# A change to a kernel

A Trainium2 kernel in raw Bass. Each change is traced through the code before it is run; then its result is given, and at the end why.

## The inputs

The reference program's inputs, by name, type and shape:

~~~text
x: float32 [256, 1024]
src: int32 [8192]
dst: int32 [8192]
L0_gnn_W_hh: float32 [2048, 1024]
L0_gnn_b_hh: float32 [1024]
L0_gnn_W_oo: float32 [2048, 1024]
L0_gnn_b_oo: float32 [1024]
L0_gnn_W_ho: float32 [2048, 1024]
L0_gnn_b_ho: float32 [1024]
L0_gnn_W_a: float32 [1024, 1]
L0_gnn_b_a: float32 [1]
L0_gnn_W_hn: float32 [2048, 1024]
L0_gnn_b_hn: float32 [1024]
L0_gnn_W_on: float32 [2048, 1024]
L0_gnn_b_on: float32 [1024]
L1_gnn_W: float32 [1024, 1024]
L1_gnn_a: float32 [1, 2048]
~~~

## The kernel

This version passes the check below. Parts that the changes do not touch are left out, as marked.

~~~python
from contextlib import ExitStack
import concourse.bass as bass
from concourse import mybir
P = 128
N = 256
D = 1024
E = 8192
NH = 64
E_HH, E_OO = 128, 640
E_ST = E_HH + E_OO
E_HO = E - E_ST
JH = E_HO // P
JS = JH // 2
JO = E_OO // P
Q = 64
# ... lines 16 to 21 left out
KC = D // P
NS = 4
NB = 4
SLOPE, EPS_L1, EPS_LN = 0.1, 1e-5, 1e-5
# ... lines 26 to 34 left out
def gnn_two_layers(nc, x, src, dst, W_hh, b_hh, W_oo, b_oo, W_ho, b_ho, W_a, b_a, W_hn, b_hn, W_on, b_on,
                   L1_W, L1_a, out):
    ctx = ExitStack()
    with ctx:
        def sb(name, shape, dt=F32, stack=ctx):
            return stack.enter_context(nc.sbuf_tensor(name, shape, dt))
        def sem(name):
            return ctx.enter_context(nc.semaphore(name))
        x_nat = sb("x_nat", [P, 2, D])
        xT_hi = sb("xT_hi", [P, KC, N], F32R)
        xT_lo = sb("xT_lo", [P, KC, N], F32R)
# ... lines 46 to 48 left out
        lo_in_raw = sb("lo_in_raw", [P, NS, 2, D], F32R)
        W_hi = sb("W_hi", [P, NB, D], F32R)
        W_lo = sb("W_lo", [P, NB, D], F32R)
        wa_bc = sb("wa_bc", [P, D])
        bias_bc = sb("bias_bc", [P, 2, D])
# ... lines 54 to 58 left out
        irow = sb("irow", [P, N + 1])
# ... lines 60 to 62 left out
        ones_f = sb("ones_f", [P, P])
# ... lines 64 to 75 left out
        oh_dist = sb("oh_dist", [P, 2, 2, 2 * P], BF16)
        oh = sb("oh", [P, 2, 2, 2 * P], F32R)
        before_ends = ExitStack()
        cum = sb("cum", [P, NC, JH], F32, before_ends)
        before_ends.close()
        sc = sb("sc", [P, U, 3, Q])
        junk = sb("junk", [P, D], BF16)
# ... lines 83 to 88 stand in the diff
        ba_bc = sb("ba_bc", [P, 1])
        before_sums = ExitStack()
        place_no = sb("place_no", [P, P, JS], BF16, before_sums)
        cle = sb("cle", [P, NT, NC], BF16, before_sums)
        before_sums.close()
        S_log = sb("S_log", [P, 3, 2, N])
        S_cnt = sb("S_cnt", [P, 3, 2, N])
# ... lines 96 to 111 left out
        hh_x = sb("hh_x", [P, 2, KC, P], F32, before_halves)
        before_halves.close()
        x_both = sb("x_both", [P, KC, 2, 2, Q], F32R, regions)
        before_hi_01 = ExitStack()
        st_oh = sb("st_oh", [P, 2, 1 + JO, N], BF16, before_hi_01)
        st_scr = sb("st_scr", [P, 2, 3, N], BF16, before_hi_01)
# ... lines 118 to 146 left out
        PT = sb("PT", [P, 2, N], F32, last)
# ... lines 148 to 150 left out
        x1 = sb("x1", [P, 2, D], F32, last)
        h1 = sb("h1", [P, 2, D], F32, last)
        y1 = sb("y1", [P, 2, D], F32, last)
        y2 = sb("y2", [P, 2, D], F32, last)
# ... lines 155 to 159 left out
        hi_apart = [hi_01[:, 0, :], hi_01[:, 1, :], hi_2[:], hi_3[:]]
# ... lines 161 to 163 left out
        ps = ctx.enter_context(nc.psum_tensor("ps", [P, 4096], F32))
        G0, G1 = ps[:, 0:2048], ps[:, 2048:4096]
# ... lines 166 to 169 left out
        def bank(b):
            return ps[:, b * 512:(b + 1) * 512]
# ... lines 172 to 183 left out
        biases_in = sem("biases_in")
        w_in = [sem(f"w_in{i}") for i in range(NS)]
# ... lines 186 to 188 left out
        chunk_used = sem("chunk_used")
        pool_done = sem("pool_done")
        dve_done = sem("dve_done")
        setup_done = sem("setup_done")
        pe_step = sem("pe_step")
        act_step = sem("act_step")
        dve_step = sem("dve_step")
# ... lines 196 to 202 left out
        gathered = sem("gathered")
        reduced = sem("reduced")
        ends_made = sem("ends_made")
        scaled = sem("scaled")
        quarter_hi = sem("quarter_hi")
        scattered = sem("scattered")
        counted = sem("counted")
# ... lines 210 to 215 stand in the diff
        for k in range(0, KC, 2):
            stream += [("ho", W_ho, k), ("hh", W_hh, k)]
        stream += [("hh", W_hh, k) for k in range(KC, 2 * KC, 2)]
        stream += [("ho", W_ho, k) for k in range(KC, 2 * KC, 2)]
        update_order = [("hn", 0), ("on", 0), ("hn", 2), ("on", 2), ("hn", 4), ("on", 4), ("hn", 6), ("hn", 8), ("on", 6),
                        ("hn", 10), ("on", 8), ("hn", 12), ("on", 10), ("hn", 14), ("on", 12), ("on", 14)]
        stream += [(name, W_hn if name == "hn" else W_on, k) for name, k in update_order]
        stream += [("l1", L1_W, k) for k in range(0, KC, 2)]
        chunks = [(name, k + i) for name, _, k in stream for i in range(2)]
        END = {"ooA": 8, "ooB": 16, "hoA": 30, "hh": 40, "hoB": 48, "hn": 76, "upd": 80, "h1": 88}
        UX = END["hoB"] + 2 * NB
        def by_pool(n):
# ... lines 228 to 235 stand in the diff
            return [m for m in range(n + 1) if split(m) and not apart(m)]
# ... lines 237 to 256 stand in the diff
            return ACT_STAGES.index(s) + 1
        def dve_at(s):
            return DVE_STAGES.index(s) + 1
        block = ctx.enter_context(nc.Block())
        @block.sync
        def _(sp):
            def x_half(k):
                own = slice(k * D // 2, (k + 1) * D // 2)
                sp.dma_start(x_nat[:, :, own], x[:, own].rearrange("(h p) d -> p h d", p=P)).then_inc(x_in[k], 16)
            x_half(0)
            for n, (name, W, k) in enumerate(stream):
                if n >= NS:
                    last_of = 2 * (n - NS) + 1
                    if not split(last_of) or apart(last_of):
                        sp.wait_ge(chunk_used, last_of + 1)
                    else:
                        sp.wait_ge(lo_made, lo_count(last_of, False))
                    if lo_count(last_of, True):
                        sp.wait_ge(lo_pool, lo_count(last_of, True))
                sp.dma_start(W_raw[:, n % NS, :, :], W[k * P:(k + 2) * P, :].rearrange("(i p) d -> p i d", p=P)) \
                  .then_inc(w_in[n % NS], 16)
                if n == 0:
                    x_half(1)
                if n == NS - 1:
                    sp.dma_start(bias_bc[:, 1, :], b_oo.partition_broadcast(P)).then_inc(biases_in, 16)
                    sp.dma_start(wa_bc[:], W_a.rearrange("d o -> (d o)").partition_broadcast(P)).then_inc(consts_in, 16)
                    sp.dma_start(ba_bc[:], b_a.partition_broadcast(P)).then_inc(consts_in, 16)
                    for to, b in ((bias_bc[:, 0, :], b_hh), (b_ho_bc[:], b_ho)):
                        sp.dma_start(to, b.partition_broadcast(P)).then_inc(biases_in, 16)
# ... lines 286 to 292 stand in the diff
            mine = [0]
            def link(ins):
                mine[0] += 1
                ins.then_inc(pool_done, 1)
                pool.wait_ge(pool_done, mine[0])
            ga = nc.gpsimd
            exact = dict(allow_small_or_imprecise_dtypes=True)
            ga.memset(eps_ln[:], EPS_LN).then_inc(eps_made, 1)
            link(ga.memset(ident[:], 0.0))
            ga.affine_select(out=ident[:], in_=ident[:], compare_op=ALU.not_equal, fill=1.0, base=0, pattern=[[-1, P]],
                             channel_multiplier=1).then_inc(ident_made, 1)
            ga.iota(irow[:], pattern=[[1, N + 1]], base=0, channel_multiplier=0, **exact).then_inc(pool_done, 1)
            ga.memset(gate[:], 1.0).then_inc(pool_done, 1)
            ga.memset(tri[:], 1.0).then_inc(pool_done, 1)
            ga.memset(ones_b[:], 1.0).then_inc(pool_done, 1)
            ga.memset(ones_f[:], 1.0).then_inc(pool_done, 1)
            ga.memset(zero_b[:], 0.0).then_inc(pool_done, 1)
            pool.wait_ge(pool_done, 7)
            mine[0] = 7
            link(ga.affine_select(out=tri[:], in_=tri[:], compare_op=ALU.is_gt, fill=0.0, base=0,
                                  pattern=[[1, P]], channel_multiplier=-1))
            link(ga.memset(gate[:, :, 0:1], 0.0))
            for q in range(2):
                link(ga.iota(pcol[q * Q:(q + 1) * Q, 0:1], pattern=[[0, 1]], base=1, channel_multiplier=1, **exact))
            link(ga.tensor_scalar(pcol[:, 1:2], pcol[:, 0:1], -1.0, None, ALU.mult))
            ga.nop().then_inc(setup_done, 1)
# ... lines 319 to 322 left out
            def lows(a, b):
                for n in range(a, b):
                    if by_pool(n):
                        pool.wait_ge(hi_made, hi_count(n))
                        hi, lo = halves(n)
                        ga.tensor_tensor(lo, W_raw[:, n // 2 % NS, n % 2, :], hi.bitcast(F32), ALU.subtract) \
                          .then_inc(lo_pool, 1)
# ... lines 330 to 332 left out
            def add_targets(t):
                pool.wait_ge(sources_in[t - 1], 16)
                pool.indirect_dma_start(row_of(t), None, tab_dram[1], bass.IndirectOffsetOnAxis(st_col[:, 1, t:t + 1], 0),
                                        compute_op=ALU.add).then_inc(rows_in[t - 1], 16)
# ... lines 337 to 342 left out
            def ends(t):
# ... lines 344 to 346 left out
                link(ga.tensor_tensor(pair, irow[:, 1:Q + 1].unsqueeze(1).unsqueeze(1).broadcast_to([P, 2, 2, Q]),
                                      keys[:, t:t + 2, 0:2].unsqueeze(3).broadcast_to([P, 2, 2, Q]), ALU.subtract))
                ga.tensor_scalar(pair, pair, 0.0, None, ALU.is_equal).then_inc(ends_made, 1)
            pool.wait_ge(dve_step, dve_at("key_u8"))
            pool.dma_start(key_dram.rearrange("k t m -> t k m"), key_u8[:]).then_inc(keys_out, 16)
            pool.wait_ge(keys_out, 16)
            for a, b in ((0, 2), (2, NT)):
                if a:
                    pool.wait_ge(chunk_used, END["hh"])
# ... lines 356 to 358 left out
            for q in range(2):
                for i, part in enumerate((xT_hi, xT_lo) if q == 0 else (xT_lo, xT_hi)):
                    ga.tensor_copy(x_both[:, :, q, i, :], part[:, :, q * Q:(q + 1) * Q]).then_inc(both_made, 1)
            for t in range(0, NT, 2):
                ends(t)
                if t % 8 == 0 and 8 <= t <= 64:
                    lows(END["hoB"] + t // 8 - 1, END["hoB"] + t // 8)
            pool.wait_ge(gathered, NT)
            link(ga.memset(pick_f[:], 0.0))
# ... lines 368 to 373 stand in the diff
        def _(act):
            sa = nc.scalar
            for k, v in enumerate((src, dst)):
                act.dma_start(edges[:, k, :], v[E_ST:E].rearrange("(p j) -> p j", p=P)).then_inc(edges_in, 16)
            for k, v in enumerate((src, dst)):
                act.dma_start(st_col[:, k, 0:1], v[0:E_HH].rearrange("(p j) -> p j", p=P)).then_inc(indices_in, 16)
                act.dma_start(st_col[:, k, 1:], v[E_HH:E_ST].rearrange("(p j) -> p j", p=P)).then_inc(indices_in, 16)
            act.wait_ge(eps_made, 1)
            sa.copy(warm[:, 0:1], eps_ln[:])
            def high(n):
                act.wait_ge(w_in[n // 2 % NS], 16 * (n // 2 // NS + 1))
                if len(in_ring(n)) > NB and not apart(n):
                    act.wait_ge(chunk_used, in_ring(n)[-1 - NB] + 1)
                sa.copy(halves(n)[0], W_raw[:, n // 2 % NS, n % 2, :]).then_inc(hi_made, 1)
            def highs(a, b):
                for n in range(a + NB, min(b + NB, len(chunks))):
                    high(n)
            def x_high(k):
                act.wait_ge(pe_step, pe_at(f"xT{k}"))
                sa.copy(flat(xT_hi, 4 * k, 4 * k + 4), G0[:, k * D:(k + 1) * D]).then_inc(act_step, 1)
            def places(k):
                own = slice(k * Q, (k + 1) * Q)
                sa.copy(place_no[:, own, :], irow[:, own].unsqueeze(2).broadcast_to([P, Q, JS])).then_inc(places_made, 1)
            def static_distances(a, b):
                for t in range(a, b):
                    for k in range(2):
                        sa.activation(st_oh[:, k, t, :], irow[:, 0:N], ACT.Abs, bias=st_colf[:, k, t:t + 1], scale=-1.0) \
                          .then_inc(st_dist_made, 1)
            def static_onehots(k):
                act.wait_ge(st_dist_made, 2 * (1 + JO))
                sa.activation(st_oh[:, k, :, :], st_oh[:, k, :, :], ACT.Relu, bias=1.0, scale=-1.0).then_inc(st_oh_made, 1)
# ... lines 405 to 416 left out
            act.wait_ge(pe_step, pe_at("x_rowsT"))
            sa.copy(hh_x[:].rearrange("p k c n -> p (k c n)"), G0).then_inc(act_step, 1)
            high(10)
            high(11)
            act.wait_ge(dve_step, dve_at("ooA_out"))
# ... lines 422 to 434 left out
            act.wait_ge(chunk_used, END["ooB"])
            sa.copy(tabs[:, 1, :, :].rearrange("p h d -> p (h d)"), G0).then_inc(act_step, 1)
            act.wait_ge(act_step, act_at("ooB_out"))
# ... lines 438 to 440 left out
            def take(T, kind, b):
                sa.copy(T[:, kind, :, :].rearrange("p h n -> p (h n)"), bank(b)).then_inc(act_step, 1)
# ... lines 443 to 451 left out
            act.wait_ge(dve_step, dve_at("hoA_b"))
# ... lines 453 to 463 left out
            for k in range(2):
                act.dma_start(bias_bc[:, k, :], L1_a[0, k * D:(k + 1) * D].partition_broadcast(P)) \
                   .then_inc(biases_in, 16)
            act.wait_ge(pe_step, pe_at("hoB_0"))
            table_high(B_tab, G1, 0, 2)
            act.wait_ge(pe_step, pe_at("hoB_1"))
            table_high(B_tab, G1, 2, 4, 0, D // 2)
            act.wait_ge(chunk_used, END["hoB"])
            table_high(B_tab, G1, 2, 4, D // 2, D // 2)
            def distance(j):
                sa.activation(oh_dist[:, j % 2, :, :], key_rows[:, :, 2 * j * P:2 * (j + 1) * P], ACT.Abs,
                              bias=pcol[:, 1:2]).then_inc(dist_made, 1)
# ... lines 476 to 491 left out
            for j in range(1, NT // 2):
# ... lines 493 to 495 left out
                if j % 4 == 2 and END["hoB"] + j // 4 < UX:
                    high(END["hoB"] + j // 4)
# ... lines 498 to 503 left out
            for k, b in enumerate((b_hn, b_on)):
                act.dma_start(bn_rows[:, k, :], b.partition_broadcast(Q)).then_inc(biases_in, 16)
            act.wait_ge(scattered, 1 + JO + NT)
            for q in range(2):
                ins = sa.copy(S_cnt[q * Q:(q + 1) * Q, 2, :, :],
                              G0[0:Q, 0:D].rearrange("p (h q n) -> p q h n", h=2, n=N)[:, q, :, :])
            ins.then_inc(act_step, 1)
            act.wait_ge(pick_made, 1)
            sa.copy(pick[:], pick_f[:])
            act.wait_ge(biases_in, 112)
            sa.copy(bn_parts[:], bn_rows).then_inc(act_step, 1)
            high(UX)
            high(UX + 1)
            act.wait_ge(dve_step, dve_at("maxima"))
            for h in range(2):
                sa.activation(S_log[:, :, h, :], S_log[:, :, h, :], ACT.Exp, bias=small[:, h:h + 1]) \
                    .then_inc(act_step, 1)
            high(UX + 2)
            high(UX + 3)
            for s in range(2):
                act.wait_ge(pe_step, pe_at(f"zT{s}"))
                sa.copy(flat(zT_hi, 4 * s, 4 * s + 4), G0[:, 0:D]).then_inc(act_step, 1)
                act.wait_ge(act_step, act_at(f"zT{s}"))
                for q in range(2):
                    ins = sa.copy(z_both[:, 4 * s:4 * s + 4, q, q, :],
# ... lines 529 to 595 stand in the diff
            mine = [0]
            def link(ins):
                mine[0] += 1
                ins.then_inc(dve_done, 1)
                dve.wait_ge(dve_done, mine[0])
            said = [0]
            def stage(name):
                assert DVE_STAGES[said[0]] == name, name
                said[0] += 1
                v.nop().then_inc(dve_step, 1)
            def low(n):
                if not by_pool(n):
                    dve.wait_ge(hi_made, hi_count(n))
                    hi, lo = halves(n)
                    v.tensor_tensor(lo, W_raw[:, n // 2 % NS, n % 2, :], hi.bitcast(F32), ALU.subtract).then_inc(lo_made, 1)
            def lows(a, b):
                for n in range(a, b):
                    low(n)
            def x_low(k):
                own = (4 * k, 4 * k + 4)
                dve.wait_ge(act_step, act_at(f"xT{k}"))
                link(v.tensor_tensor(flat(xT_lo, *own), G0[:, k * D:(k + 1) * D], flat(xT_hi, *own).bitcast(F32),
                                     ALU.subtract))
# ... lines 619 to 623 left out
            def tile_values(s, k):
                cols = slice(s * JS, (s + 1) * JS)
                link(v.tensor_tensor(tile_val[:, :, k, :], tile_oh[:],
                                     val[:, k, cols].unsqueeze(2).broadcast_to([P, JS, NT]), ALU.mult))
# ... lines 628 to 653 left out
            dve.wait_ge(pe_step, pe_at("totals"))
# ... lines 655 to 680 left out
            dve.wait_ge(chunk_used, END["ooA"])
            dve.wait_ge(biases_in, 48)
# ... lines 683 to 710 left out
            dve.wait_ge(pe_step, pe_at("perm0"))
# ... lines 712 to 716 left out
            def oo_logit(t):
                dve.wait_ge(rows_in[t - 1], 16)
                link(v.scalar_tensor_tensor(junk[:], row_of(t), 0.0, wa_bc[:], ALU.max, ALU.mult,
                                            accum_out=st_logit[:, t:t + 1]))
            def hh_logit():
                acc = G0[:, 0:D]
                dve.wait_ge(chunk_used, END["hh"])
                link(v.tensor_tensor(acc, acc, bias_bc[:, 0, :], ALU.add))
                link(v.scalar_tensor_tensor(junk[:], acc, 0.0, wa_bc[:], ALU.max, ALU.mult,
                                            accum_out=st_logit[:, 0:1]))
# ... lines 727 to 733 left out
            def static_operands(t, nth):
                if nth >= 2:
                    dve.wait_ge(scattered, nth - 1)
# ... lines 737 to 767 left out
            dve.wait_ge(pe_step, pe_at("perm1"))
# ... lines 769 to 771 left out
            dve.wait_ge(pe_step, pe_at("keysT"))
# ... lines 773 to 776 left out
            dve.wait_ge(act_step, act_at("C_hh"))
# ... lines 778 to 781 left out
            dve.wait_ge(chunk_used, END["hoA"])
# ... lines 783 to 790 left out
            dve.wait_ge(act_step, act_at("C_oo"))
# ... lines 792 to 802 left out
            for kind, sums in ((1, "L_oo"), (0, "L_hh")):
                dve.wait_ge(act_step, act_at(sums))
# ... lines 805 to 812 left out
            def reduce_tile(t):
                acc = ps[:, (1 + t % NG) * D:(2 + t % NG) * D]
                dve.wait_ge(gathered, t + 1)
                v.scalar_tensor_tensor(acc, acc, 0.0, wa_bc[:], ALU.max, ALU.mult,
                                       accum_out=keys[:, t, 2:3]).then_inc(reduced, 1)
# ... lines 818 to 823 left out
            dve.wait_ge(act_step, act_at("counts"))
            mean_logits(2)
            link(v.tensor_reduce(small[:, 2:4], S_log[:, 2, :, :], AX, ALU.max))
            link(v.tensor_tensor(small[:, 2:4], small[:, 2:4], small[:, 44:46], ALU.max))
            link(v.tensor_scalar(small[:, 0:2], small[:, 2:4], -1.0, None, ALU.mult))
            stage("maxima")
            for h in range(2):
                dve.wait_ge(act_step, act_at(f"soft{h}"))
                link(v.tensor_tensor(S_log[:, :, h, :], S_log[:, :, h, :], S_cnt[:, :, h, :], ALU.mult))
                link(v.tensor_tensor(S_log[:, 0, h, :], S_log[:, 0, h, :], S_log[:, 1, h, :], ALU.add))
                link(v.scalar_tensor_tensor(S_log[:, 0, h, :], S_log[:, 0, h, :], 1.0, S_log[:, 2, h, :],
                                            ALU.mult, ALU.add, accum_out=small[:, 4 + h:5 + h]))
            link(v.tensor_scalar(small[:, 6:8], small[:, 4:6], 0.0, None, ALU.is_equal))
            link(v.tensor_tensor(small[:, 4:6], small[:, 4:6], small[:, 6:8], ALU.add))
            link(v.reciprocal(small[:, 6:8], small[:, 4:6]))
            for h in range(2):
                link(v.tensor_scalar(S_log[:, 0, h, :], S_log[:, 0, h, :], small[:, 6 + h:7 + h], None, ALU.mult))
            stage("P")
            dve.wait_ge(pe_step, pe_at("PT"))
            link(v.tensor_copy(PT[:].rearrange("p h n -> p (h n)"), bank(0)))
            stage("PT")
            lows(UX, UX + NB)
            dve.wait_ge(act_step, act_at("parts"))
            link(v.tensor_tensor(bn_parts[Q // 2:Q], bn_rows[Q // 2:Q], bn_parts[Q // 2:Q].bitcast(F32), ALU.subtract))
            stage("parts")
            for s in range(2):
                dve.wait_ge(act_step, act_at(f"zT{s}"))
                own = (4 * s, 4 * s + 4)
                link(v.tensor_tensor(flat(zT_lo, *own), G0[:, 0:D], flat(zT_hi, *own).bitcast(F32), ALU.subtract))
                for q in range(2):
                    of = (slice(None), slice(*own), slice(q * Q, (q + 1) * Q))
                    link(v.tensor_copy(z_both[:, slice(*own), q, 1 - q, :], zT_lo[of]))
                dve.wait_ge(act_step, act_at(f"both{s}"))
                stage(f"zT{s}")
# ... lines 858 to 864 stand in the diff
                                            accum_out=y_sums[rows_of, 0:1]))
# ... lines 866 to 912 stand in the diff
            for k in range(2):
                dot(1, k, 0, 512, dot_parts[:, 0, k:k + 1])
            dve.wait_ge(chunk_used, END["h1"])
            for k in range(2):
                dot(1, k, 512, D, dot_parts[:, 1, k:k + 1])
                link(v.tensor_tensor(dots[:, 1, k:k + 1], dot_parts[:, 0, k:k + 1], dot_parts[:, 1, k:k + 1], ALU.add))
# ... lines 919 to 936 stand in the diff
            def elu_and_add(h, a, b, exp, relu, total):
                own = slice(a, b)
                dve.wait_ge(act_step, act_at(exp))
                link(v.scalar_tensor_tensor(y2[:, h, own], y2[:, h, own], 1.0, x1[:, h, own], ALU.min, ALU.add))
                dve.wait_ge(act_step, act_at(relu))
                link(v.scalar_tensor_tensor(y1[:, h, own], y1[:, h, own], small[:, 6 + h:7 + h], y2[:, h, own],
                                            ALU.mult, ALU.add, accum_out=total))
            dve.wait_ge(x1_less_one, 1)
            elu_and_add(0, 0, D, "h_exp0", "h_relu0", y_sums[:, 0:1])
            mean(0, "mean2")
            elu_and_add(1, 0, 512, "h_exp1", "h_relu1", y_sums[:, 2:3])
# ... lines 948 to 960 stand in the diff
            mm = nc.tensor.matmul
            said = [0]
            def stage(ins, name):
                assert PE_STAGES[said[0]] == name, name
                said[0] += 1
                ins.then_inc(pe_step, 1)
# ... lines 967 to 969 left out
            def dense(a, b, acc, hi, lo, blocks, first, end):
                for n in range(a, b):
                    W1, W0 = split_chunk(n)
                    for m in range(blocks):
                        for x_part, W_parts in ((hi, (W1, W0)), (lo, (W1,))):
                            for f in range(0, D, 512):
                                for W in W_parts:
                                    ins = mm(acc[:, m * D + f:m * D + f + 512], x_part(n - first, m), W[:, f:f + 512],
                                             start=(n == first and x_part is hi and W is W1),
                                             stop=(n == end - 1 and x_part is lo))
                    ins.then_inc(chunk_used, 1)
            def x_dense(a, b, acc, first=None, end=None):
                dense(a, b, acc, lambda c, m: xT_hi[:, c, m * P:(m + 1) * P],
                      lambda c, m: xT_lo[:, c, m * P:(m + 1) * P], 2, a if first is None else first,
                      b if end is None else end)
            def last_of_hoB():
                for m, columns in ((0, (0, 512)), (1, (0,)), (1, (512,))):
                    for n in range(END["hh"] + NB, END["hoB"]):
                        W1, W0 = split_chunk(n)
                        c = n - END["hh"]
                        for part, Ws in ((xT_hi, (W1, W0)), (xT_lo, (W1,))):
# ... lines 991 to 994 left out
                        if columns == (512,):
                            ins.then_inc(chunk_used, 1)
# ... lines 997 to 1007 left out
            def hh_dense(a, b):
                for n in range(a, b):
                    row = chunks[n][1]
                    pe.wait_ge(w_in[n // 2 % NS], 16 * (n // 2 // NS + 1))
# ... lines 1012 to 1014 left out
                    ins.then_inc(chunk_used, 1)
# ... lines 1016 to 1018 left out
            def perm(s):
                pe.wait_ge(dve_step, dve_at(f"placed{s}"))
# ... lines 1021 to 1030 left out
            def scatter_static(t, nth):
                logits = bank(0 if t == 0 else 2)
                pe.wait_ge(st_made, nth + 1)
# ... lines 1034 to 1041 left out
            pe.wait_ge(dve_step, dve_at("xT0"))
            x_dense(0, 3, G1, 0, END["ooA"])
            pe.wait_ge(setup_done, 1)
            pe.wait_ge(dve_step, dve_at("tot"))
# ... lines 1046 to 1049 left out
            pe.wait_ge(dve_step, dve_at("totals"))
# ... lines 1051 to 1056 left out
            pe.wait_ge(act_step, act_at("hh_x"))
            x_dense(END["ooA"], END["ooB"], G0)
            pe.wait_ge(dve_step, dve_at("ooA_out"))
            hoA_dense(16, 18)
            pe.wait_ge(act_step, act_at("ooB_out"))
# ... lines 1062 to 1066 left out
            pe.wait_ge(dve_step, dve_at("keys"))
# ... lines 1068 to 1073 left out
            pe.wait_ge(dve_step, dve_at("key_u8"))
# ... lines 1075 to 1078 left out
            pe.wait_ge(dve_step, dve_at("hoA_lo"))
            hoB = (G1, END["hh"], END["hoB"])
            x_dense(END["hh"], END["hh"] + 1, *hoB)
            pe.wait_ge(act_step, act_at("C_hh"))
# ... lines 1083 to 1092 left out
            pe.wait_ge(act_step, act_at("L_hh"))
# ... lines 1094 to 1116 left out
            for t in range(NT):
                of_source, of_target, column, _ = load(t)
                if t == 0:
                    pe.wait_ge(dve_step, dve_at("hoB_lo"))
# ... lines 1121 to 1123 left out
            def update(a, b, parts=(0, 1)):
                for n in range(a, b):
# ... lines 1126 to 1146 left out
                    if 1 in parts:
                        ins.then_inc(chunk_used, 1)
            pe.wait_ge(both_made, 4)
            pe.wait_ge(reduced, NT - (NT - 1) % NG)
            update(END["hoB"], END["hoB"] + 2)
            for t in range(NT - LAG, NT):
                scatter(t, load(t + LAG)[2])
            update(END["hoB"] + 2, UX)
            pe.wait_ge(dve_step, dve_at("P"))
            for hs in range(2):
                for hd in range(2):
                    ins = nc.tensor.transpose(bank(0)[:, hs * N + hd * P:hs * N + (hd + 1) * P],
                                              S_log[:, 0, hd, hs * P:(hs + 1) * P], ident[:])
            stage(ins, "PT")
            pe.wait_ge(dve_step, dve_at("PT"))
            for s in range(2):
                if s == 1:
                    pe.wait_ge(dve_step, dve_at("zT0"))
                for c in range(4):
                    for hs in range(2):
                        d = 4 * s + c
                        ins = mm(G0[:, c * N:(c + 1) * N], x_nat[:, hs, d * P:(d + 1) * P], PT[:, hs, :],
                                 start=(hs == 0), stop=(hs == 1))
                stage(ins, f"zT{s}")
                update(UX + 2 * s, UX + 2 * s + 2)
                if s == 1:
                    pe.wait_ge(dve_step, dve_at("parts"))
                    for acc, k, columns in ((G0[:, D:2 * D], 0, slice(Q, Q + P)), (G1[:, 0:D], 1, slice(Q, Q + P)),
                                            (G1[:, D:2 * D], 1, slice(0, P))):
                        for f in range(0, D, 512):
                            mm(acc[:, f:f + 512], pick[:, columns], bn_parts[:, k, f:f + 512], start=False, stop=False,
                               skip_group_check=True)
            update(UX + 4, 70)
            pe.wait_ge(dve_step, dve_at("zT1"))
# ... lines 1181 to 1192 stand in the diff
                for part, Ws in ((xT_hi, (W1, W0)), (xT_lo, (W1,))):
                    for f in columns:
                        for W in Ws:
# ... lines 1196 to 1217 stand in the diff
            def hp(hs, n, hd):
                return mm(G1[:, hs * D + n * 512:hs * D + (n + 1) * 512], PT[:, hd, hs * P:(hs + 1) * P],
                          h1[:, hd, n * 512:(n + 1) * 512], start=(hd == 0), stop=(hd == 1))
# ... lines 1221 to 1234 stand in the diff
                stage(ins, f"hp{1 + n}")
_INS = ['x', 'src', 'dst', 'L0_gnn_W_hh', 'L0_gnn_b_hh', 'L0_gnn_W_oo', 'L0_gnn_b_oo', 'L0_gnn_W_ho', 'L0_gnn_b_ho',
        'L0_gnn_W_a', 'L0_gnn_b_a', 'L0_gnn_W_hn', 'L0_gnn_b_hn', 'L0_gnn_W_on', 'L0_gnn_b_on', 'L1_gnn_W', 'L1_gnn_a']
def kernel(**inputs):
    import numpy as _np
    import concourse.bacc as _bacc
    from concourse import mybir as _mybir
# ... lines 1242 to 1248 left out
    args.append(nc.dram_tensor("out_0_dram", (N, D), F32, kind="ExternalOutput").ap())
# ... lines 1250 to 1252 left out
~~~

## The check

Each version is built for the chip and then run in the instruction-level simulator with its race detector on. The run must end, and the outputs must be finite and agree with the reference within bounds. A version can fail by a data race, a semaphore race, a deadlock, NaN or inf, wrong values, a read of memory that it has not written, or a refusal by the build. The simulator fills memory that was never written with NaN and refuses most reads of bytes that still belong to an earlier tile.

## Change 1, to the kernel above

~~~diff
--- before.py
+++ after.py
@@ -83,6 +83,7 @@
         small = sb("small", [P, 64])
         dots, dot_parts = (small[:, k:k + 4].rearrange("p (h k) -> p h k", h=2) for k in (34, 38))
         y_sums, less_mean, squares, rstd = (small[:, k:k + 4] for k in (46, 50, 54, 58))
+        slopes = small[:, 14:16]
         eps_ln = sb("eps_ln", [P, 1])
         warm = sb("warm", [P, 2])
         deviations = sb("deviations", [P, 2])
@@ -210,6 +211,7 @@
         both_made = sem("both_made")
         pick_made = sem("pick_made")
         x1_less_one = sem("x1_less_one")
+        less_target = sem("less_target")
         squared = sem("squared")
         out_in = sem("out_in")
         stream = [("oo", W_oo, k) for k in range(0, 2 * KC, 2)]
@@ -228,8 +230,10 @@
             return END["hoB"] <= n < UX
         def split(n):
             return chunks[n][0] != "hh"
+        def late(n):
+            return n >= END["upd"]
         def apart(n):
-            return END["hoB"] + NB <= n < UX
+            return END["hoB"] + NB <= n < UX or END["upd"] <= n < END["upd"] + 2
         def hi_count(n):
             return sum(split(m) for m in range(n + 1))
         def in_ring(n):
@@ -237,20 +241,23 @@
         def ring(n):
             return (len(in_ring(n)) - 1) % NB
         def halves(n):
+            in_place = lo_in_raw[:, n // 2 % NS, n % 2, :]
+            if late(n):
+                return (hi_apart[2 + n - END["upd"]] if apart(n) else W_hi[:, ring(n), :]), in_place
             if apart(n):
-                return hi_apart[n - END["hoB"] - NB], lo_in_raw[:, n // 2 % NS, n % 2, :]
+                return hi_apart[n - END["hoB"] - NB], in_place
             return W_hi[:, ring(n), :], W_lo[:, ring(n), :]
         def lo_count(n, pool):
             return sum(split(m) and by_pool(m) == pool for m in range(n + 1))
         PE_STAGES = ["xT0", "xT1", "totals", "x_rowsT", "perm0", "perm1", "keysT", "hoB_0", "hoB_1", "PT", "zT0", "zT1", "q1",
-                     "x1T0", "x1T1", "h_0", "h_1", "albc", "hp0", "sums", "hp1", "hp2"]
+                     "x1T0a", "x1T0b", "x1T1", "h_0", "h_1", "albc", "sums", "hp0", "hp1", "hp2"]
         ACT_STAGES = ["xT0", "xT1", "hh_x", "ooB_out", "C_hh", "C_oo", "L_oo", "L_hh", "counts", "parts", "soft0", "soft1", "zT0", "both0", "zT1",
-                      "both1", "q0_low", "q1_low", "sd0", "x1T0", "sd1", "x1T1", "h1_0", "h1_1",
-                      "exp0", "exp1", "h_relu0", "h_exp0", "h_exp1", "h_relu1", "h_exp2", "h_relu2", "sd2", "sd3", "out3"]
+                      "both1", "q0_low", "q1_low", "sd0", "x1T0a", "sd1", "x1T0b", "x1T1", "h1_0", "h1_1a", "h1_1",
+                      "exp0", "exp1", "h_exp0", "h_relu0", "h_exp1", "h_relu1", "h_exp2", "h_relu2", "sd2"]
         DVE_STAGES = ["xT0", "xT1", "tot", "totals", "columns", "ooA_out", "placed0", "placed1", "keys", "key_u8", "hoA_b",
                       "hoA_lo", "hoB_lo", "maxima", "P", "PT", "parts", "zT0",
-                      "zT1", "mean0", "x1_0", "mean1", "x1T0", "x1_1", "x1T1", "dots0", "al", "dots1", "lr0", "lr1", "ET0", "ET1",
-                      "row_sums", "mean2", "mean3", "out0", "scale3", "out1"]
+                      "zT1", "mean0", "x1_0a", "mean1", "x1T0a", "x1_0b", "x1_1", "x1T0b", "x1T1", "dots0", "al", "dots1",
+                      "ET0", "ET1", "row_sums", "mean2", "mean3", "square2", "out0", "out1"]
         def pe_at(s):
             return PE_STAGES.index(s) + 1
         def act_at(s):
@@ -286,7 +293,7 @@
             sp.wait_ge(dve_step, dve_at("out0"))
             sp.dma_start(out[0:P, :], y2[:, 0, :]).then_inc(out_in, 16)
             sp.wait_ge(dve_step, dve_at("out1"))
-            sp.dma_start(out[P:N, 0:512], y2[:, 1, 0:512]).then_inc(out_in, 16)
+            sp.dma_start(out[P:P + Q, :], y2[0:Q, 1, :]).then_inc(out_in, 16)
             sp.wait_ge(out_in, 48)
         @block.gpsimd
         def _(pool):
@@ -368,6 +375,8 @@
             for r in (0, Q // 2):
                 link(ga.memset(pick_f[r:r + 1, 0:P], 1.0))
             ga.nop().then_inc(pick_made, 1)
+            pool.wait_ge(biases_in, 112)
+            ga.tensor_scalar(bias_bc[:, 1, :], bias_bc[:, 1, :], -1.0, None, ALU.mult).then_inc(less_target, 1)
             pool.wait_ge(pe_step, pe_at("x1T1"))
             ga.tensor_scalar(x1[:], x1[:], -1.0, None, ALU.add).then_inc(x1_less_one, 1)
         @block.scalar
@@ -529,67 +538,77 @@
                                   zT_hi[:, 4 * s:4 * s + 4, q * Q:(q + 1) * Q])
                 ins.then_inc(act_step, 1)
                 highs(UX + 2 * s, UX + 2 * s + 2)
-            highs(UX + 4, END["hn"])
+            highs(UX + 4, END["upd"] + 2 - NB)
             def deviation(h, waste):
                 sa.activation(waste, y1[:, h, :], ACT.Square, bias=less_mean[:, h:h + 1], accum_out=squares[:, h:h + 1]) \
                     .then_inc(squared, 1)
-            def root(h, nth):
+            def root(a, b, nth):
                 act.wait_ge(squared, nth)
-                sa.activation(deviations[:, h:h + 1], squares[:, h:h + 1], ACT.Sqrt, bias=eps_ln[:, 0:1], scale=1.0 / D) \
+                sa.activation(deviations[:, a:b], squares[:, a:b], ACT.Sqrt, bias=eps_ln[:, 0:1], scale=1.0 / D) \
                     .then_inc(act_step, 1)
             def warm_up(func, to):
                 sa.activation(warm[:, to:to + 1], eps_ln[:, 0:1], func)
-            def x1_high(h):
-                act.wait_ge(pe_step, pe_at(f"x1T{h}"))
-                sa.copy(xT_hi[:, :, h * P:(h + 1) * P], G0[:, h * D:(h + 1) * D].rearrange("p (c n) -> p c n", n=P)) \
-                    .then_inc(act_step, 1)
+            def x1_high(h, a, b, stage_of):
+                act.wait_ge(pe_step, pe_at(stage_of))
+                sa.copy(xT_hi[:, a:b, h * P:(h + 1) * P],
+                        G0[:, h * D + a * P:h * D + b * P].rearrange("p (c n) -> p c n", n=P)).then_inc(act_step, 1)
             warm_up(ACT.Sqrt, 0)
             act.wait_ge(chunk_used, END["hn"])
             sa.copy(y2[0:Q, 0, :], G0[Q:P, D:2 * D]).then_inc(act_step, 1)
             act.wait_ge(pe_step, pe_at("q1"))
             sa.copy(y2[Q:P, 0, :], G1[0:Q, 0:D]).then_inc(act_step, 1)
-            highs(END["hn"], END["hn"] + 2)
+            high(END["upd"] + 2)
+            high(END["upd"] + 3)
             act.wait_ge(dve_step, dve_at("mean0"))
             deviation(0, x1[:, 0, :])
-            root(0, 1)
-            highs(END["hn"] + 2, END["upd"])
-            x1_high(0)
+            root(0, 1, 1)
+            high(END["upd"] + 4)
+            x1_high(0, 0, KC // 2, "x1T0a")
             act.wait_ge(dve_step, dve_at("mean1"))
             deviation(1, x1[:, 1, :])
-            root(1, 2)
-            x1_high(1)
-            highs(END["upd"], END["h1"])
+            root(1, 2, 2)
+            high(END["upd"] + 5)
+            x1_high(0, KC // 2, KC, "x1T0b")
+            x1_high(1, 0, KC, "x1T1")
+            high(END["upd"] + 6)
+            high(END["upd"] + 7)
             warm_up(ACT.Exp, 1)
-            for h in range(2):
-                act.wait_ge(dve_step, dve_at(f"dots{h}"))
-                sa.copy(h1[:, h, :], G1[:, h * D:(h + 1) * D]).then_inc(act_step, 1)
-            for h in range(2):
-                act.wait_ge(dve_step, dve_at(f"lr{h}"))
-                sa.activation(PT[:, h, :], PT[:, h, :], ACT.Exp, scale=-1.0).then_inc(act_step, 1)
+            def h_copy(h, a, b):
+                sa.copy(h1[:, h, a:b], G1[:, h * D + a:h * D + b]).then_inc(act_step, 1)
+            def powers(h):
+                sa.activation(PT[:, h, :], G0[:, 0:N], ACT.Exp, bias=dots[:, h, 1:2], scale=-1.0)
+                sa.activation(y2[:, 1, h * N:(h + 1) * N], G0[:, 0:N], ACT.Exp, bias=slopes[:, h:h + 1], scale=-SLOPE) \
+                    .then_inc(act_step, 1)
+            act.wait_ge(pe_step, pe_at("h_0"))
+            h_copy(0, 0, D)
+            act.wait_ge(pe_step, pe_at("h_1"))
+            h_copy(1, 0, 512)
+            act.wait_ge(chunk_used, END["h1"])
+            h_copy(1, 512, D)
+            act.wait_ge(pe_step, pe_at("albc"))
+            powers(0)
+            act.wait_ge(dve_step, dve_at("dots1"))
+            powers(1)
             def positive(h, a, b):
                 sa.activation(y1[:, h, a:b], G1[:, h * D + a:h * D + b], ACT.Relu).then_inc(act_step, 1)
             def exponential(h, a, b):
                 sa.activation(y2[:, h, a:b], G1[:, h * D + a:h * D + b], ACT.Exp, scale=small[:, 6 + h:7 + h]) \
                     .then_inc(act_step, 1)
             act.wait_ge(pe_step, pe_at("hp0"))
-            positive(0, 0, D)
             act.wait_ge(dve_step, dve_at("row_sums"))
             exponential(0, 0, D)
+            positive(0, 0, D)
             for part, (a, b) in ((1, (0, 512)), (2, (512, D))):
                 act.wait_ge(pe_step, pe_at(f"hp{part}"))
                 exponential(1, a, b)
                 positive(1, a, b)
-            act.wait_ge(dve_step, dve_at("mean2"))
-            deviation(0, h1[:, 0, :])
-            root(0, 3)
+            warm_up(ACT.Sqrt, 0)
             act.wait_ge(dve_step, dve_at("mean3"))
             deviation(1, h1[:, 1, :])
-            root(1, 4)
-            act.wait_ge(dve_step, dve_at("scale3"))
-            sa.activation(y2[:, 1, 512:D], y1[:, 1, 512:D], ACT.Identity, bias=small[:, 10:11], scale=rstd[:, 1:2]) \
-                .then_inc(act_step, 1)
-            act.wait_ge(act_step, act_at("out3"))
-            act.dma_start(out[P:N, 512:D], y2[:, 1, 512:D]).then_inc(out_in, 16)
+            act.wait_ge(dve_step, dve_at("square2"))
+            root(0, 2, 3)
+            act.wait_ge(dve_step, dve_at("out1"))
+            act.dma_start(out[P + Q:N, :], y2[Q:P, 1, :]).then_inc(out_in, 16)
         @block.vector
         def _(dve):
             v = nc.vector
@@ -858,7 +877,7 @@
                 lows(UX + NB + 2 * s, UX + NB + 2 * s + 2)
             link(v.tensor_tensor(S_cnt[:, 0, :, :], S_cnt[:, 0, :, :], S_cnt[:, 1, :, :], ALU.add))
             link(v.tensor_tensor(S_cnt[:, 0, :, :], S_cnt[:, 0, :, :], S_cnt[:, 2, :, :], ALU.add))
-            lows(UX + NB + 4, END["upd"])
+            lows(UX + NB + 4, END["upd"] + 2)
             def merge(acc, part, rows_of):
                 link(v.tensor_tensor(acc, acc, part, ALU.add))
                 link(v.scalar_tensor_tensor(y1[rows_of, 0, :], acc, 0.0, x_nat[rows_of, 0, :], ALU.max, ALU.add,
@@ -866,47 +885,53 @@
             def mean(h, name):
                 link(v.tensor_scalar(less_mean[:, h:h + 1], y_sums[:, h:h + 1], -1.0 / D, None, ALU.mult))
                 stage(name)
-            def inverse(h, deviation):
-                dve.wait_ge(act_step, act_at(deviation))
-                link(v.reciprocal(rstd[:, h:h + 1], deviations[:, h:h + 1]))
+            def inverse(a, b, name):
+                dve.wait_ge(act_step, act_at(name))
+                link(v.reciprocal(rstd[:, a:b], deviations[:, a:b]))
             def normalise(dest, part, h):
                 link(v.tensor_scalar(dest, part, less_mean[:, h:h + 1], rstd[:, h:h + 1], ALU.add, ALU.mult))
-            def x1_low(h):
-                dve.wait_ge(act_step, act_at(f"x1T{h}"))
+            def x1_low(h, a, b, name):
+                dve.wait_ge(act_step, act_at(name))
                 own = slice(h * P, (h + 1) * P)
-                link(v.tensor_tensor(xT_lo[:, :, own], G0[:, h * D:(h + 1) * D].rearrange("p (c n) -> p c n", n=P),
-                                     xT_hi[:, :, own].bitcast(F32), ALU.subtract))
-                stage(f"x1T{h}")
+                link(v.tensor_tensor(xT_lo[:, a:b, own],
+                                     G0[:, h * D + a * P:h * D + b * P].rearrange("p (c n) -> p c n", n=P),
+                                     xT_hi[:, a:b, own].bitcast(F32), ALU.subtract))
+                stage(name)
             dve.wait_ge(act_step, act_at("q0_low"))
             merge(G0[0:Q, D:2 * D], y2[0:Q, 0, :], slice(0, Q))
             dve.wait_ge(act_step, act_at("q1_low"))
             merge(G1[Q:P, 0:D], y2[Q:P, 0, :], slice(Q, P))
             mean(0, "mean0")
-            low(END["upd"])
-            inverse(0, "sd0")
-            normalise(x1[:, 0, :], y1[:, 0, :], 0)
-            stage("x1_0")
+            low(END["upd"] + 2)
+            inverse(0, 1, "sd0")
+            normalise(x1[:, 0, 0:512], y1[:, 0, 0:512], 0)
+            stage("x1_0a")
             dve.wait_ge(chunk_used, END["upd"])
             link(v.scalar_tensor_tensor(y1[:, 1, :], G1[:, D:2 * D], 0.0, x_nat[:, 1, :], ALU.max, ALU.add,
                                         accum_out=y_sums[:, 1:2]))
             mean(1, "mean1")
-            low(END["upd"] + 1)
-            x1_low(0)
-            inverse(1, "sd1")
+            x1_low(0, 0, KC // 2, "x1T0a")
+            low(END["upd"] + 3)
+            normalise(x1[:, 0, 512:D], y1[:, 0, 512:D], 0)
+            stage("x1_0b")
+            inverse(1, 2, "sd1")
             normalise(x1[:, 1, :], y1[:, 1, :], 1)
             stage("x1_1")
-            lows(END["upd"] + 2, END["upd"] + NB)
-            x1_low(1)
-            lows(END["upd"] + NB, END["h1"])
+            low(END["upd"] + 4)
+            x1_low(0, KC // 2, KC, "x1T0b")
+            low(END["upd"] + 5)
+            x1_low(1, 0, KC, "x1T1")
+            lows(END["upd"] + 6, END["h1"])
             def dot(h, k, a, b, total):
                 link(v.scalar_tensor_tensor(y1[:, h, a:b], G1[:, h * D + a:h * D + b], 1.0, bias_bc[:, k, a:b],
                                             ALU.mult, ALU.mult, accum_out=total))
             def source_dots(h):
                 link(v.tensor_scalar(y2[:, 0, h * P:(h + 1) * P], ident[:], dots[:, h, 0:1], None, ALU.mult))
-            dve.wait_ge(biases_in, 80)
+            dve.wait_ge(less_target, 1)
             dve.wait_ge(pe_step, pe_at("h_0"))
             for k in range(2):
                 dot(0, k, 0, D, dots[:, 0, k:k + 1])
+            link(v.tensor_scalar(slopes[:, 0:1], dots[:, 0, 1:2], SLOPE, None, ALU.mult))
             stage("dots0")
             source_dots(0)
             dve.wait_ge(pe_step, pe_at("h_1"))
@@ -919,18 +944,15 @@
                 if k == 0:
                     source_dots(1)
                     stage("al")
+            link(v.tensor_scalar(slopes[:, 1:2], dots[:, 1, 1:2], SLOPE, None, ALU.mult))
             stage("dots1")
-            dve.wait_ge(pe_step, pe_at("albc"))
-            for h in range(2):
-                link(v.tensor_scalar(PT[:, h, :], G0[:, 0:N], dots[:, h, 1:2], None, ALU.add))
-                link(v.scalar_tensor_tensor(PT[:, h, :], PT[:, h, :], SLOPE, PT[:, h, :], ALU.mult, ALU.max))
-                stage(f"lr{h}")
             for h in range(2):
                 dve.wait_ge(act_step, act_at(f"exp{h}"))
+                link(v.tensor_tensor(PT[:, h, :], PT[:, h, :], y2[:, 1, h * N:(h + 1) * N], ALU.min))
                 link(v.tensor_tensor(PT[:, h, :], PT[:, h, :], S_cnt[:, 0, h, :], ALU.mult))
                 stage(f"ET{h}")
             dve.wait_ge(pe_step, pe_at("sums"))
-            link(v.tensor_scalar(small[:, 4:6], G0[:, 512:1024].rearrange("p (h n) -> p h n", h=2)[:, :, 0],
+            link(v.tensor_scalar(small[:, 4:6], G0[:, 512:512 + 2 * 512].rearrange("p (h n) -> p h n", h=2)[:, :, 0],
                                  EPS_L1, None, ALU.add))
             link(v.reciprocal(small[:, 6:8], small[:, 4:6]))
             stage("row_sums")
@@ -948,13 +970,13 @@
             elu_and_add(1, 512, D, "h_exp2", "h_relu2", y_sums[:, 3:4])
             link(v.tensor_tensor(y_sums[:, 1:2], y_sums[:, 2:3], y_sums[:, 3:4], ALU.add))
             mean(1, "mean3")
-            inverse(0, "sd2")
+            link(v.scalar_tensor_tensor(h1[:, 0, :], y1[:, 0, :], less_mean[:, 0:1], y1[:, 0, :], ALU.add, ALU.mult,
+                                        accum_out=squares[:, 0:1]))
+            stage("square2")
+            inverse(0, 2, "sd2")
             normalise(y2[:, 0, :], y1[:, 0, :], 0)
             stage("out0")
-            inverse(1, "sd3")
-            link(v.tensor_scalar(small[:, 10:11], less_mean[:, 1:2], rstd[:, 1:2], None, ALU.mult))
-            stage("scale3")
-            normalise(y2[:, 1, 0:512], y1[:, 1, 0:512], 1)
+            normalise(y2[:, 1, :], y1[:, 1, :], 1)
             stage("out1")
         @block.tensor
         def _(pe):
@@ -1181,12 +1203,12 @@
             update(70, END["hn"])
             update(END["hn"], END["upd"], (0,))
             update(END["hn"], END["upd"], (1,))
-            def transpose_x1(h):
-                pe.wait_ge(dve_step, dve_at(f"x1_{h}"))
-                for c in range(KC):
+            def transpose_x1(h, a, b, ready, name):
+                pe.wait_ge(dve_step, dve_at(ready))
+                for c in range(a, b):
                     ins = nc.tensor.transpose(G0[:, h * D + c * P:h * D + (c + 1) * P], x1[:, h, c * P:(c + 1) * P],
                                               ident[:])
-                stage(ins, f"x1T{h}")
+                stage(ins, name)
             def h_chunk(n, m, columns):
                 W1, W0 = split_chunk(n)
                 c = n - END["upd"]
@@ -1196,22 +1218,27 @@
                             ins = mm(G1[:, m * D + f:m * D + f + 512], part[:, c, m * P:(m + 1) * P], W[:, f:f + 512],
                                      start=(c == 0 and part is xT_hi and W is W1), stop=(c == KC - 1 and part is xT_lo))
                 return ins
-            transpose_x1(0)
-            pe.wait_ge(dve_step, dve_at("x1T0"))
-            for n in range(END["upd"], END["upd"] + NB):
+            both = END["upd"] + 6
+            transpose_x1(0, 0, KC // 2, "x1_0a", "x1T0a")
+            pe.wait_ge(dve_step, dve_at("x1T0a"))
+            for n in range(END["upd"], both):
+                if n == END["upd"] + KC // 2:
+                    pe.wait_ge(dve_step, dve_at("x1T0b"))
                 h_chunk(n, 0, (0, 512))
                 if n == END["upd"] + 1:
-                    transpose_x1(1)
+                    transpose_x1(0, KC // 2, KC, "x1_0b", "x1T0b")
+                if n == END["upd"] + 2:
+                    transpose_x1(1, 0, KC, "x1_1", "x1T1")
             pe.wait_ge(dve_step, dve_at("x1T1"))
-            for n in range(END["upd"], END["upd"] + NB):
+            for n in range(END["upd"], both):
                 h_chunk(n, 1, (0, 512)).then_inc(chunk_used, 1)
-            for n in range(END["upd"] + NB, END["h1"]):
+            for n in range(both, END["h1"]):
                 ins = h_chunk(n, 0, (0, 512))
             stage(ins, "h_0")
-            for n in range(END["upd"] + NB, END["h1"]):
+            for n in range(both, END["h1"]):
                 ins = h_chunk(n, 1, (0,))
             stage(ins, "h_1")
-            for n in range(END["upd"] + NB, END["h1"]):
+            for n in range(both, END["h1"]):
                 h_chunk(n, 1, (512,)).then_inc(chunk_used, 1)
             pe.wait_ge(dve_step, dve_at("al"))
             stage(mm(G0[:, 0:N], ones_f[:], y2[:, 0, 0:N], start=True, stop=True), "albc")
@@ -1221,14 +1248,14 @@
             for hd in range(2):
                 pe.wait_ge(dve_step, dve_at(f"ET{hd}"))
                 pe.wait_ge(act_step, act_at("h1_1"))
+                for hs in range(2):
+                    ins = mm(bank(1 + hs)[:, 0:1], PT[:, hd, hs * P:(hs + 1) * P], ones_f[:, 0:1],
+                             start=(hd == 0), stop=(hd == 1))
+                if hd == 1:
+                    stage(ins, "sums")
                 for n in range(2):
                     ins = hp(0, n, hd)
             stage(ins, "hp0")
-            for hs in range(2):
-                for hd in range(2):
-                    ins = mm(G0[:, 512 + hs * N:512 + hs * N + 1], PT[:, hd, hs * P:(hs + 1) * P], ones_f[:, 0:1],
-                             start=(hd == 0), stop=(hd == 1))
-            stage(ins, "sums")
             for n in range(2):
                 for hd in range(2):
                     ins = hp(1, n, hd)
~~~

### Trace

1. Hunks in order.
- `slopes = small[:, 14:16]`; new semaphore `less_target`.
- `late`, `apart` and `halves`: chunks 80..87 keep the low half in `lo_in_raw`; 80 and 81 take their high half in `hi_apart[2]` and `hi_apart[3]`.
- The three stage lists are rewritten.
- SP and ACT each store half the rows of `y2[:, 1]`.
- Pool negates `bias_bc[:, 1, :]`.
- ACT: high order, split x1 copies, h1 copies without the dots wait, two exponentials per half, one root for both halves.
- DVE: low order, split normalise and x1_low, `ALU.min`, square on DVE.
- PE: split transposes, `both` = 86, row sums in `bank(1 + hs)`.

2. Ring counts. END["upd"] is 80 and UX is 56; apart is 52..55 plus 80, 81. `in_ring` therefore omits 80 and 81. For n = 82 the ring ends 76, 77, 78, 79, 82, so `in_ring(n)[-1 - NB] + 1` is 77. For 83 it is 78, for 84 it is 79, for 85 it is 80, for 86 it is 83 and for 87 it is 84. Each is the count after the PE used the chunk that held that W_hi slot.

3. ACT issue order of highs. `highs(UX + 4, END["upd"] + 2 - NB)` is `highs(60, 78)`, that is `range(64, 82)`. Then come 82, 83, 84, 85, 86, 87. The order is ascending with no gap, so `hi_count` on DVE stays valid.

4. Does high(80) overwrite hi_2 before the PE has read chunk 54? `not apart(n)` skips its wait. The preceding high(79) waits for chunk_used 75 + 1 = 76, and ACT is in order, so chunks 54 and 55 (count 56) are finished. Whether hi_2 and hi_3 share bytes with a tensor of `last` is in left-out lines.

5. Low halves in place: W_raw slot 40 % 4 = 0 for 80 and 81. DVE writes after `hi_made`, so ACT has read the raw bytes. SP's largest `last_of` is 2 * 39 + 1 = 79, so no load follows into the slots of 80..87. Closed.

6. Could the waits cycle?
- DVE `lows(64, 82)` needs high(81), which needs count 76, w_in of stream 40 (lo 73) and no later DVE stage.
- high(82..85) need at most 80, reached by `update(END["hn"], END["upd"], (1,))`.
- PE x1T0a needs x1_0a, which needs low(82) and sd0.
- ACT x1T0a follows high(84). DVE mean1, x1_low(a), low(83), x1_0b follow.
- PE reaches h_chunk(81, 0), then the second transpose; after h_chunk(82, 0) the third, which needs x1_1, hence sd1. ACT gives sd1 after mean1, before it waits for PE x1T0b.
- At n = 84 PE waits for DVE x1T0b, after low(84). h_chunk(85) needs low(85), issued before x1_low(1).
- high(86) needs 83, after h_chunk(82, 1), which needs x1T1; DVE reaches lows(86, 88) only after that stage.
No cycle appears.

7. Stage lists. DVE issues mean0, x1_0a, mean1, x1T0a, x1_0b, x1_1, x1T0b, x1T1, dots0, al, dots1, ET0, ET1, row_sums, mean2, mean3, square2, out0, out1, which matches. ACT issues sd0, x1T0a, sd1, x1T0b, x1T1, three h copies, exp0, exp1, then exp before relu for each part, then sd2; that matches. PE puts sums before hp0, as listed.

8. PSUM of the transposes: x1T0a fills bank 0, x1T0b bank 1, x1T1 banks 2 and 3. ACT and DVE read bank 0 while the PE writes bank 1 or G1. The q0 merge on banks 2 and 3 precedes mean0, hence x1_1. Columns and chunks of xT_hi and xT_lo written during matmuls are disjoint from those being read until the x1T0b and x1T1 waits.

9. Negated target. `biases_in` totals 16 + 32 + 32 + 32 = 112, so the Pool wait means every bias has landed, row 0 too. DVE waits `less_target`, raised by the Pool instruction itself. SP and ACT issue those DMAs without waiting on this Pool step. Both operands are SBUF, legal for GpSimd.

10. Attention arithmetic. With t negated, PT = exp(-(s + t)) and y2 = exp(-0.1(s + t)), since slopes is 0.1 times the negated dot. exp(-max(z, 0.1z)) is the minimum of the two, as `ALU.min` computes. slopes column 0 precedes dots0 and hence al and albc; column 1 precedes dots1, for which ACT waits. y2[:, 1, 0:512] does not meet y2[:, 0, 0:256], which the PE reads for albc.

11. Row sums. hd is now the outer loop, so two groups are open together. `bank(1 + hs)` gives banks 1 and 2, so one `start=True` cannot clear the other's written bits, a hazard the Trainium skill's PSUM page states per bank and quadrant. DVE reads G0 columns 512 and 1024, the first of each bank. Closed by that rearrange.

12. Concurrent reads: `h_copy(0, 0, D)` now waits only for pe h_0, as `dot(0, k, ...)` does. ACT and DVE may read banks 4 and 5 together; likewise bank 6 after h_1 and bank 7 after count 88. No bytes are written, so no value depends on order. The Trainium skill's PSUM page does say that two engines reading one bank and quadrant at once collide on silicon. Whether the race detector counts read against read is not settled by the code. It stays open as the main risk.

13. Writes after these reads: hp into G1 waits ET0 (DVE past the dots) and act h1_1 (copies done). `positive` and `exponential` follow hp0. y2[:, 1] is rewritten after row_sums, hence after both minima.

14. Tail. sum((y - m) * y) equals sum((y - m)^2), so squares[:, 0] is right. `squared` reaches 3 with deviation(1); root waits also for square2. h1[:, 0, :] as waste follows hp2 through h_exp2. out_in gets 16 three times, which is 48, and the rows P..P+Q and P+Q..N cover the half once.

15. Weighing: semaphore counts, rings, stages and values all close. The riskiest new access is ACT's h1 copy beside DVE's dots in the same G1 banks; being read against read, no data conflict follows, and the later writers are closed by `pe.wait_ge(act_step, act_at("h1_1"))` and the ET0 wait. Second is the unseen placement of hi_2 and hi_3. The forecast is a pass, with a bank conflict as the likeliest way to fail.

Verdict before the run: it passes the check (chance of passing: 68 in 100).

### Result

The version failed with a data race.

~~~text
PsumBankConflict: PSUM bank conflict (core 0): Activation READ(ps) and the earlier DVE READ(ps) both use PSUM bank 4, partitions 0-31, and nothing orders them: the earlier instruction is DVE instruction #295 and engine Activation is only synchronized with DVE instructions through #294.
Prior Instruction I-1802 : DVE TensorScalarPtr wait:S[pe_step]>=17 out=[dt.float32@y1_set:[[2048, 128], [1, 1024]], dt.float32@small_set+34:[[64, 128], [1, 1]]] in=[dt.float32@ps_set+2048:[[4096, 128], [1, 1024]], 1, dt.float32@bias_bc_set:[[2048, 128], [1, 1024]]] op0=AluOpType.mult reverse0=False op1=AluOpType.mult reverse1=False apply_transpose=False is_tensor_scalar_addr=False is_scalar_tensor_tensor=True is_tensor_tensor_scan=False negate_second_output=False  update:S[dve_done]++1
Current Instruction I-1103 : ACT TensorCopy wait:S[pe_step]>=17 out=[dt.float32@h1_set:[[2048, 128], [1, 1024]]] in=[dt.float32@ps_set+2048:[[4096, 128], [1, 1024]]]  update:S[act_step]++1
~~~

## Trying a fix

Step 12 found it: bank 4 is `G1[:, 0:512]`; I-1103 is `h_copy(0, 0, D)`, I-1802 a `dot(0, k, 0, D, ...)`, both released by `pe_step` 17, `h_0`. The copies from banks 6 and 7 have the same slip against `dot(1, ...)`; each needs a DVE stage.

~~~diff
--- before.py
+++ after.py
@@ -580,9 +580,9 @@
                 sa.activation(y2[:, 1, h * N:(h + 1) * N], G0[:, 0:N], ACT.Exp, bias=slopes[:, h:h + 1], scale=-SLOPE) \
                     .then_inc(act_step, 1)
-            act.wait_ge(pe_step, pe_at("h_0"))
+            act.wait_ge(dve_step, dve_at("dots0"))
             h_copy(0, 0, D)
-            act.wait_ge(pe_step, pe_at("h_1"))
+            act.wait_ge(dve_step, dve_at("al"))
             h_copy(1, 0, 512)
-            act.wait_ge(chunk_used, END["h1"])
+            act.wait_ge(dve_step, dve_at("dots1"))
             h_copy(1, 512, D)
             act.wait_ge(pe_step, pe_at("albc"))
~~~

`dots0` follows the reads of banks 4 and 5, `al` those of bank 6, `dots1` those of bank 7. DVE itself waited for `h_0`, `h_1` and count 88, so the PE writes stay ordered. None of these stages needs a later ACT step, so no cycle arises. Counts and stage lists are unchanged. What remains is a second fault hidden in the attention or the tail, or numbers outside the bounds; a pass is likely. Chance of passing: 84 in 100.

The patched version passed the check.

The run confirms that ordering the reads of banks 4 to 7 passes; not run on a chip. The patch cures the fault but adds more order than needed. `al` also follows a bank 7 dot and `source_dots(1)`, though `h_copy(1, 0, 512)` needs only the bank 6 dots. `h_copy(1, 512, D)` still stands before `powers(0)`, so `powers(0)` now waits for `dots1` too, and can no longer run beside the DVE's last bank 7 dot. The three waits were tried together only; no run tested any one of them by itself, and the message names only bank 4.

## Why change 1 failed

The deciding rule is on the Trainium skill's PSUM page: two engines may not access one bank and quadrant at once, reads against reads included. Before the change, `act.wait_ge(dve_step, dve_at(f"dots{h}"))` held each copy back until the DVE's dots were done.

A chip would be harmed where the reads overlap, which is likely since one increment releases both: the page measured ScalarE-read with VectorE-read raising `PSUM_COLLISION` and mostly wrong data.

The trace in hindsight. Step 12 found the exact place, but argued "No bytes are written, so no value depends on order", which is false by the page it cites, where colliding readers mostly get wrong data. It also left open "Whether the race detector counts read against read"; the page includes reads against reads, and the message shows that the detector counts them.

Step 15 repeated the error as "being read against read, no data conflict follows" and forecast a pass. Its closing lines, the `h1_1` and ET0 waits, order the later PE writers and put nothing between ACT's copy and the DVE's dots.

The printed diff sufficed: it deletes the `dots{h}` wait in front of the copies, while `dot` and `h_copy` read the same `G1` columns. Step 12 was also right that banks 6 and 7 had the same exposure; the patched version orders those too. The ring, load and bias counts recount correctly. Step 8 has one harmless slip: the PE writes nothing while bank 0 is read for `x1T0a`, since `pe.wait_ge(dve_step, dve_at("x1T0a"))` stands right after the first transposes.

To carry over. When a change lets ScalarE read a PSUM bank on the producer's semaphore instead of after VectorE's reads of that bank, look for an order between the two readers. On trn2 two engines reading one bank and quadrant at once is a collision, even though neither writes.
